# A change to a kernel

A Trainium2 kernel in raw Bass. Each change is traced through the code before it is run; then its result is given, and at the end why.

## The inputs

From the reference program:

~~~python
kernel_name = 'mk_metaformer_d1_conv_nchw256_r2_3c3033'
~~~

The reference program's inputs, by name, type and shape:

~~~text
x: float32 [1, 128, 40, 40]
L0_conv_w_qkv: float32 [384, 128]
L0_conv_b_qkv: float32 [384]
L0_conv_w_proj: float32 [128, 128]
L0_conv_b_proj: float32 [128]
L0_ffn_router_w: float32 [8, 128]
L0_ffn_w1: float32 [8, 128, 128]
L0_ffn_b1: float32 [8, 128]
L0_ffn_w2: float32 [8, 128, 128]
L0_ffn_b2: float32 [8, 128]
~~~

## The kernel

This version passes the check below. Parts that the changes do not touch are left out, as marked.

~~~python
from contextlib import ExitStack
import numpy as np
import concourse.bass as bass
from concourse import mybir
F32 = mybir.dt.float32
I32 = mybir.dt.int32
ALU = mybir.AluOpType
ACT = mybir.ActivationFunctionType
AX = mybir.AxisListType.X
C = 128
HEADS = 8
HC = C // HEADS
SZ = 40
L = SZ * SZ
K = 17
PAD = K // 2
K2 = K * K
PS = SZ + 2 * PAD
IMG = 3168
IMGP = PS + IMG
SLAB = (PS + 1) * K
NU = 9
FRONT, REAR = C - 1 - K, C - 1
GAP = REAR + FRONT
ZBUF = GAP + C * SLAB
NZK, NZV = 4, 4
SKEW = 1079
BIG = 1e30
Q = 400
NQ = L // Q
NB = 3
NC3 = 3 * C + K
KTW = NU * C + K
GW = 26
YP = SZ + 2 * 8 - 1
NCC = HC - 1
KH = SZ + 8
BOFF = 80
BW = 208
HB = C // 2
TKW = 216
NSPLIT = 4
KIMX = PS * (PS + 1)
NX = SZ + NCC - 1
GX = NX * (PS + 1)
GX0 = 21
XC = 4
NXC = SZ // XC
XE = XC * SZ
GROUPS = ((0, 4), (4, 8), (8, 12), (12, 15))
GIMG = (SZ - 1) * PS + SZ + NCC
TW = 32
NTW = C // TW
TS = TW // HC
NPS = TS + 1
PW, PL = 34, 8
PN = PL + PW * SZ + 4
NR = 23
E8 = 8
TT = 100
NT = L // TT
CT = Q // TT
PHASES = ((0,), (1,), (2, 3))
VGROUPS = 4
VD = (3, 3, 2, 2)
VQ = 8 * NCC
NATB = (7, 6, 7, 7)
PERMB = (0, 1, 2, 2)
CENB = (0, 1, 2, 7)
RNB = (4, 5, 4, 5)
SMALL = ((4, 0, 32), (1, 416, 424), (2, 400, 408))
COMBB = (4, 4, 2, 7)
YB = 3
BYPE = 3
NLINK = 17
def lanes():
    s = C - 1 - np.arange(C)
    co = 97 * s % C
    assert ((K2 * co) % C == s).all()
    return s, co, K2 * co // C
def consts():
# ... lines 82 to 109 left out
    t["edge_y"] = np.stack([yy & (p % 8 == a)[:, None] for a in range(8)], 1)
    j = np.arange(NPS)[None, None] + TS * (p[:, None, None] // TW)
    yy = y[None, :, None]
    t["slot_o"] = (p[:, None, None] >= HC * (j - 1) + yy % HC) & (p[:, None, None] < HC * j + yy % HC)
    t["row_of"] = np.arange(NR)[None] == (p // 8 + p % 8)[:, None]
    t["head_of"] = head[:, None] == p[None] % 8
    t["unperm"] = (HC * (p % 8) + p // 8)[:, None] == p[None]
    t["perm"] = t["unperm"].T
    t["slot_of"] = (np.arange(56)[None] - 24) == head[:, None]
    t["iota"] = np.broadcast_to(np.arange(8) - 8, (C, 8))
    off, at, parts = 0, {}, []
    for n, a in t.items():
        a = np.asarray(a, np.float32).reshape(C, -1)
        at[n] = (off, a.shape[1])
        off += a.shape[1]
        parts.append(a)
    return at, np.ascontiguousarray(np.concatenate(parts, 1))
CAT, CTAB = consts()
def touched_tile(u, i):
    top = 8 * u + TS * i + NPS - 2
    ys = [y for y in range(SZ) if 8 * u + TS * i - GW <= y + y // HC <= top]
    return (ys[0], ys[-1] + 1) if ys else None
EDGES = [x for x in range(SZ) if not PAD <= x < SZ - PAD]
def inner(x):
    return PAD <= x < SZ - PAD
def inner_until(x):
    return sum(inner(i) for i in range(x + 1))
# ... lines 137 to 148 left out
def turns(x):
    olds = [x - 2, x - 1] if x >= 2 else [x - 1]
    if len(olds) == 2 and olds[0] // K == olds[1] // K:
        return [("turn2", olds[0] % K, olds[0] // K)]
    return [("turn1", o % K, o // K) for o in olds]
def program(nc, x_in, wq_t, wqr_t, wk_t, wv_t, wp_t, bq_rot, bq_n, bkv, bproj, rw_t, w1, b1_t, w2, b2, ctab, out):
    with ExitStack() as ctx:
        def sb(name, cols, dt=F32):
            return ctx.enter_context(nc.sbuf_tensor(name, [C, cols], dt))
        def sem(name):
            return ctx.enter_context(nc.semaphore(name))
        def dram(name, n):
            return nc.dram_tensor(name, [n], F32, kind="Internal")
        def v(t, off, *dims, parts=C, p0=0):
            pitch = t[:].ap[0][0]
            return bass.AP(t[:].tensor, t[:].offset + p0 * pitch + off, [[pitch, parts]] + [list(d) for d in dims])
        def dv(t, off, *dims):
            return bass.AP(t[:].tensor, off, [list(d) for d in dims])
        con = sb("con", CTAB.shape[1])
        def cv(name, *dims, off=0, parts=C):
            o, n = CAT[name]
            return v(con, o + off, *(dims or [(1, n)]), parts=parts)
        kimg, vimg = sb("kimg", IMGP), sb("vimg", IMGP)
        xt, xln = sb("xt", 3 * NCC * SZ), sb("xln", NCC * XE)
        qrot, sbd = sb("qrot", SZ * YP), sb("sbd", SZ * YP)
        ebs = sb("ebs", L + 2 * NU * C)
        ebd, skb = ebs[:, 0:L], ebs[:, L:L + 2 * NU * C]
        wide = sb("wide", L + NX * SZ)
        frot = wide[:, 0:L]
        tok = frot
        att = [v(kimg, L + k * Q, (1, Q)) for k in range(NQ)]
        fin = [v(vimg, L + k * Q, (1, Q)) for k in range(NQ)]
        rn = [v(qrot, k * Q, (1, Q)) for k in range(NQ)]
        lg = wide[:, L:2 * L]
        dkx = wide[:, L:L + NX * SZ]
        qn = frot
        qb = [xln]
        qy = ebd
        den, rt = sb("den", SZ * NB), sb("rt", SZ * NB)
        uv = [sb(f"uv{i}", SLAB) for i in range(2)]
        sk = [skb[:, i * NU * C:(i + 1) * NU * C] for i in range(2)]
        zt = sb("zt", 3 * NU * C)
        slabs = sb("slabs", 2 * NU * C + 2 * KTW + 4 * 8 * KH + 2 * 8 * KH)
# ... lines 192 to 203 left out
        prb = sb("prb", 2 * L)
        pr = [prb[:, i * L:(i + 1) * L] for i in range(2)]
        kh = [prb[:, i * KTW:(i + 1) * KTW] for i in range(2)]
        kx = prb[:, 0:KIMX]
# ... lines 208 to 227 left out
        ps = ctx.enter_context(nc.psum_tensor("ps", [C, 8 * 512], F32))
        def bank(b, *dims, off=0, parts=C, p0=0):
            return v(ps, 512 * b + off, *dims, parts=parts, p0=p0)
        kimd, vimd = dram("kimd", (C + 2 * HC + 1) * KIMX), dram("vimd", (C + 2 * HC) * IMGP)
        qd = dram("qd", C * L)
        zsl = dram("zsl", (NZK + NZV) * ZBUF + GAP)
        frd = dram("frd", 2 * C * L)
        combd = dram("combd", E8 * L)
        names = """x_in w_q w_kv w_late consts const_set zero_img zero_buf gaps_in
            mean_ready centred sq_ready var_ready std_ready rstd_ready rstd_spread normed
            k_ready v_ready k_copied v_copied qn_ready qn_copied qn_out
            bq_scaled qy_ready qy_copied qr_ready qr_copied
            kx_zero kx_copied kx_out vim_out vim_in dk_ready gv_ready qb_zero kmul kadd
            zslab zt_ready zt_copied
            qhalf_in slab_copied w_ready inj_ready kt_half kt_turned scores_done shifted exps pt_done mask_ready masked inner_out
            kh_zero kh_copied eb_red av_done o_used fd_ready
            late_mats rot_first rot_out eb_perm eb_out vprod vprod_late vused vused_late rden rexp_ready r_nat rn_out att_nat
            xb_ready cen_ready cen_sq cen_out cen_var cen_std cen_rstd rstd_wide tokens logit_ready route second
            comb_t comb_copied h_ready comb_out c_ready gelu_done weighted y_done y_evac s_ready out_sent""".split()
        S = {n: sem(n) for n in names}
        zstored = [sem(f"zstored{i}") for i in range(2)]
        zskewed = [sem(f"zskewed{i}") for i in range(2)]
        stored = [sem(f"stored{i}") for i in range(2)]
        skewv = [sem(f"skewv{i}") for i in range(2)]
        gk_in = [sem(f"gk_in{i}") for i in range(2)]
        q_in = [sem(f"q_in{i}") for i in range(2)]
# ... lines 254 to 256 left out
        ZORDER = (0, 1, 2, 3)
        RROWS = ((0, 16, 0), (9, 32, 16), (25, 40, 39))
        TURNED = []
# ... lines 260 to 265 left out
        def zt_bank(n, g):
            return 4 + (3 * n + g) % 4
        def zrow(b):
            return b * ZBUF + GAP
        def store_slab(eng, b, src, done):
            eng.dma_start(dv(zsl, zrow(b), (SLAB, C), (1, SLAB)), src[:]).then_inc(done, 16)
        def load_skewed(eng, b, dst, off, done):
            eng.dma_start(v(dst, off, (1, SKEW)),
                          dv(zsl, zrow(b) - FRONT, (SLAB + 1, C), (1, SKEW))).then_inc(done, 16)
        def images_out(eng, img, d, done):
            eng.dma_start(dv(d, 0, (IMGP, C), (1, IMGP)), img[:]).then_inc(done, 16)
            eng.dma_start(dv(d, C * IMGP, (IMGP, 2 * HC), (1, IMGP)), v(img, 0, (1, IMGP), parts=2 * HC)).then_inc(done, 16)
        def images_in(eng, d, before, own, done):
            n = 8 * NCC
            eng.dma_start(v(before, 0, (1, GIMG), parts=n),
                          dv(d, (2 * HC + 1) * IMGP + 17 * PS + K + 1 - HC, (IMGP + 1, NCC), (HC * IMGP, 8), (1, GIMG))
                          ).then_inc(done, 16)
            eng.dma_start(v(own, 0, (1, GIMG), parts=n),
                          dv(d, K + 1 - HC, (IMGP + 1, NCC), (HC * IMGP, 8), (1, GIMG))).then_inc(done, 16)
        def edges_in(eng, part):
            a, n = ((0, GX0), (GX0, NX - GX0))[part]
            for dst, row in zip(gk[part], (2 * HC + 1, 0)):
                eng.dma_start(v(dst, 0, (1, n * (PS + 1)), parts=8 * NCC),
                              dv(kimd, row * KIMX + (K + 1 - HC + a) * (PS + 1), (KIMX + PS + 1, NCC), (HC * KIMX, 8),
                                 (1, n * (PS + 1)))).then_inc(gk_in[part], 16)
        def live(cc):
            return 8 * (NCC - cc)
        def vgroup(k, j):
            return sum(VD[:k]) + j
        def vlate(k, j):
            return sum(VGROUPS - n for n in VD[:k]) + j - VD[k]
        def members(j):
            return len(range(j, NCC, VGROUPS))
        def late_buf(n):
            return L * (n & 1)
        def weight_slab(k, e):
            return v(slabs, e * Q, (1, Q))
        def tiles_of(p):
            return CT * PHASES[p][0], CT * len(PHASES[p])
        def rt_(p, i, *dims):
            n = tiles_of(p)[1]
            return v(lg, (0, 300, 600)[p] + i * n * 8, *(dims or [(8, n), (1, 8)]), parts=TT)
        def comb_t(k):
            return v(pm[k // 2], k % 2 * Q, (1, Q), parts=E8)
        def comb_at(k):
            p = min(k, 2)
            return (0, 300, 600)[p] + 8 * (CT * k - tiles_of(p)[0])
        def rows_of(k):
            todo = []
            for g, (a, z, o) in enumerate(RROWS):
                lo, hi = max(a, 10 * k), min(z, 10 * k + 10)
                if lo < hi:
                    todo.append((g, lo, hi, SZ * (o + lo - a)))
            return todo
        def bands(x):
            full, split = halves_of(x)
            todo = []
            for dst, b, tiles in ((0, 0, [t for t in range(NB * NTW) if not full[t]]),
                                  (0, 1, [t for t in range(NB * NTW) if full[t]]), (1, 2, split)):
                for o in range(2):
                    own = tiles[o::2]
                    if own:
                        todo.append((dst, split[0] if dst else 0, own[0], len(own), b))
            return todo
        def bands_until(x):
            return sum(len(bands(i)) for i in range(x + 1))
        mm = nc.tensor.matmul
        def up_bank(k, e):
            return (1, 0, 5)[(E8 * (k - 1) + e) % 3] if k else (0, 5)[e & 1]
        @block.sync
        def _(sp):
# ... lines 337 to 350 left out
            def zk_store(n):
                sp.wait_ge(S["zslab"], n + 1)
                store_slab(sp, ZORDER[n], uv[n & 1], zstored[n & 1])
            def zk_load(n):
                sp.wait_ge(zstored[n & 1], 16 * (n // 2 + 1))
                if n >= 2:
                    sp.wait_ge(S["zt_ready"], 3 * (n - 1))
                load_skewed(sp, ZORDER[n], sk[n & 1], K * ZORDER[n], zskewed[n & 1])
            def q_load(c, g):
                if c < 2:
                    sp.wait_ge(S["qb_zero"], 2)
                    sp.wait_ge(S["qn_out"], 16)
                else:
                    sp.wait_ge(S["kmul"], XC * (c - 1))
                for cc in range(*GROUPS[g]):
                    n = NCC - cc
                    sp.dma_start(v(qb[c & 1], cc * XE, (1, XE), parts=8 * n),
                                 dv(qd, cc * L + c * XE, (0, n), (HC * L, 8), (1, XE))).then_inc(q_in[c & 1], 16)
# ... lines 369 to 394 left out
            def store(x):
                sp.wait_ge(S["slab_copied"], x + 1)
                if x >= NZV:
                    sp.wait_ge(skewv[x & 1], 16 * ((x - NZV) // 2 + 1))
                store_slab(sp, NZK + x % NZV, uv[x & 1], stored[x & 1])
            def load(x):
                sp.wait_ge(stored[x & 1], 16 * (x // 2 + 1))
                if x < 2:
                    sp.wait_ge(S["dk_ready"], 2)
                else:
                    sp.wait_ge(S["av_done"], x - 1)
                load_skewed(sp, NZK + x % NZV, sv[x & 1], 0, skewv[x & 1])
# ... lines 407 to 426 left out
                if i == SZ - 3:
                    sp.wait_ge(S["kt_turned"], 36)
                    sp.wait_ge(S["vim_out"], 32)
                    sp.wait_ge(S["kmul"], SZ)
                    images_in(sp, vimd, gv, gv_own, S["vim_in"])
            sp.wait_ge(S["gv_ready"], 1)
            sp.dma_start(v(w1s, 0, (C, E8), (1, C)), w1.rearrange("e d f -> d e f")).then_inc(S["w_late"], 16)
            sp.dma_start(v(w2s, 0, (C, E8), (1, C)), w2.rearrange("e d f -> d e f")).then_inc(S["w_late"], 16)
            def turn_out(a, z, done):
                for i in range(2):
                    sp.dma_start(dv(frd, i * C * L + a * Q, (L, C), (1, (z - a) * Q)), frot[:, a * Q:z * Q]).then_inc(done, 16)
            def turn_in(k):
                for y0, y1 in TURNED[k]:
                    r0 = K * y0 % C
                    sp.dma_start(v(sbd, y0 * SZ, (SZ, y1 - y0), (1, SZ)),
                                 dv(frd, r0 * L + y0 * SZ, (L, C), (K * L + SZ, y1 - y0), (1, SZ))).then_inc(nat_in[k], 16)
            sp.wait_ge(S["fd_ready"], SZ)
            turn_out(0, 1, S["rot_first"])
            turn_out(1, NQ, S["rot_out"])
            sp.wait_ge(S["inj_ready"], SZ)
            sp.wait_ge(S["rot_first"], 32)
            turn_in(0)
            sp.wait_ge(S["rot_out"], 32)
            for k in range(1, NQ):
                turn_in(k)
            def result(k):
                sp.wait_ge(S["y_evac"], k + 1)
                sp.dma_start(out[:, k * Q:(k + 1) * Q], fin[k]).then_inc(S["out_sent"], 16)
            result(0)
            sp.wait_ge(S["comb_copied"], NQ)
            sp.dma_start(dv(combd, 0, (Q, E8), (1, Q)), comb_t(NQ - 1)).then_inc(S["comb_out"], 16)
            sp.wait_ge(S["comb_out"], 16)
            sp.wait_ge(S["vused_late"], vlate(NQ - 1, VGROUPS - 1) + 1)
            sp.dma_start(v(slabs, 0, (1, E8 * Q)), dv(combd, 0, (0, C), (1, E8 * Q))).then_inc(weights_in, 16)
            for k in range(1, NQ):
                result(k)
            sp.wait_ge(S["out_sent"], 16 * NQ)
        @block.gpsimd
        def _(pool):
            gp = nc.gpsimd
            gp.memset(pm[0][:], 0.0).then_inc(S["zero_buf"], 1)
            gp.memset(kimg[:], 0.0).then_inc(S["zero_img"], 1)
            gp.memset(vimg[:], 0.0).then_inc(S["zero_img"], 1)
            pool.wait_ge(S["x_in"], 16 * NQ)
            pool.dma_start(con[:], ctab).then_inc(S["consts"], 16)
            gp.memset(pm[1][:], 0.0).then_inc(S["zero_buf"], 1)
            for i in range(2):
                gp.memset(sk[i][:], 0.0).then_inc(S["zero_buf"], 1)
            for i in range(2):
                gp.memset(v(sv[i], SKEW, (1, NU * C - SKEW)), 0.0).then_inc(S["zero_buf"], 1)
                gp.memset(v(kt[i], NU * C, (1, K)), 0.0).then_inc(S["zero_buf"], 1)
            gp.memset(qrot[:], 0.0).then_inc(S["zero_buf"], 1)
            gp.memset(sbd[:], 0.0).then_inc(S["zero_buf"], 1)
            pool.wait_ge(S["var_ready"], 1)
            gp.memset(kx, 0.0).then_inc(S["kx_zero"], 1)
            pool.wait_ge(S["qy_ready"], NQ)
            for i in range(2):
                gp.memset(qb[i][:], 0.0).then_inc(S["qb_zero"], 1)
            def spread(x):
                if x >= 2:
                    pool.wait_ge(S["scores_done"], NB * (x - 1))
                for dst, d0, a, n, b in bands(x):
                    gp.tensor_tensor(v((wb, wsplit)[dst][x & 1], TW * (a - d0), (2 * TW, n), (8, 4), (1, 8)),
                                     cv("band", (8, n), (K, 4), (1, 8), off=BOFF - 7 + x + 4 * a - HB * b),
                                     v((qrot, qhalf)[(a + b) & 1], x * YP + 4 * a, (8, n), (1, 4), (1, 8)), ALU.mult
                                     ).then_inc(S["w_ready"], 1)
            def boundary(x):
                pool.wait_ge(S["kadd"], x + 1)
                gp.tensor_tensor(v(inj[x & 1], 0, (8, KH), (1, 8)), cv("hot_of", (0, KH), (1, 8)),
                                 v(sbd, x * YP, (1, KH), (1, 8)), ALU.mult).then_inc(S["inj_ready"], 1)
            def mask(x):
                n = EDGES.index(x)
                if n >= 2:
                    pool.wait_ge(S["masked"], EDGES[n - 2] + 1)
                gp.tensor_tensor(v(mx[n & 1], 0, (SZ, 6), (1, SZ)), cv("rm", (SZ, 6), (1, SZ)),
                                 cv("cm", (SZ, 6), (0, SZ), off=x), ALU.mult).then_inc(S["mask_ready"], 1)
            def boundary_mul(x):
                c, xi = divmod(x, XC)
                pool.wait_ge(q_in[c & 1], 16 * NCC * (c // 2 + 1))
                if x >= 3:
                    pool.wait_ge(S["kadd"], x - 2)
                pool.wait_ge(S["kmul"], x)
                n = 8 * NCC
                gp.tensor_tensor(v(kprod[x % 3], 0, (1, NCC), (NCC, SZ), parts=n),
                                 v(qb[c & 1], xi * SZ, (XE, NCC), (1, SZ), parts=n),
                                 v(dkx, x * SZ, (SZ, NCC), (1, SZ), parts=n), ALU.mult).then_inc(S["kmul"], 1)
            pool.wait_ge(S["consts"], 16)
            pool.wait_ge(S["qr_copied"], NQ)
# ... lines 515 to 523 left out
            for i in range(SZ + 2):
                if i >= 1 and i + 1 < SZ:
                    pool.wait_ge(S["kt_turned"], i + 1)
                if 2 <= i + 1 < SZ:
                    spread(i + 1)
                if 2 <= i < SZ and not inner(i):
                    mask(i)
                if i + 3 < SZ:
                    boundary_mul(i + 3)
                if 2 <= i + 1 < SZ:
                    boundary(i + 1)
                if i == SZ - 1:
                    pool.wait_ge(S["vim_in"], 32)
                    gp.tensor_tensor(v(gv, 0, (1, GIMG), parts=8 * NCC), v(gv, 0, (1, GIMG), parts=8 * NCC),
                                     v(gv_own, 0, (1, GIMG), parts=8 * NCC), ALU.subtract).then_inc(S["gv_ready"], 1)
            def rexp_rows(k):
                if k == 0:
                    pool.wait_ge(S["rden"], 1)
                    pool.wait_ge(S["pt_done"], SZ)
                for g, lo, hi, at in rows_of(k):
                    last = gp.tensor_tensor(v(rexp, at, (SZ, hi - lo), (1, SZ)), v(rt, g, (0, hi - lo), (NB, SZ)),
                                            cv("row_of", (1, hi - lo), (0, SZ), off=lo - (HC * g - 7)), ALU.mult)
                last.then_inc(S["rexp_ready"], 1)
            def late_product(k, j):
                n, m = vlate(k, j), members(j)
                pool.wait_ge(S["eb_out"], k + 1)
                if n == 0:
                    pool.wait_ge(S["av_done"], SZ)
                    pool.wait_ge(S["gv_ready"], 1)
                if n >= 2:
                    pool.wait_ge(S["vused_late"], n - 1)
                src = v(scn, 2 * Q + k * Q, (0, m), (SZ, 10), (1, SZ), parts=VQ)
                gp.tensor_tensor(v(slabs, late_buf(n), (Q, m), (SZ, 10), (1, SZ), parts=VQ), src,
                                 v(gv, j + 10 * k * PS, (VGROUPS, m), (PS, 10), (1, SZ), parts=VQ), ALU.mult
                                 ).then_inc(S["vprod_late"], 1)
            def start_sum(k):
                pool.wait_ge(S["tokens"], k + 1)
                gp.tensor_tensor(fin[k], xt[:, k * Q:(k + 1) * Q], xln[:, k * Q:(k + 1) * Q], ALU.add
                                 ).then_inc(S["s_ready"], 1)
# ... lines 563 to 570 left out
            for k in range(NQ):
                start_sum(k)
        def norm_scalar(act, n0, src, dst, eps):
            for k in range(NQ):
                act.wait_ge(S["centred"], n0 + k + 1)
                nc.scalar.activation(dst[:, k * Q:(k + 1) * Q], src[:, k * Q:(k + 1) * Q], ACT.Square
                                     ).then_inc(S["sq_ready"], 1)
            act.wait_ge(S["var_ready"], n0 // NQ + 1)
            nc.scalar.activation(v(stat, 0, (1, NT), parts=TT), bank(0, (1, NT), parts=TT), ACT.Sqrt,
                                 bias=epst[0:TT, eps:eps + 1]).then_inc(S["std_ready"], 1)
# ... lines 581 to 591 left out
            def image(dst, b, ready, copied):
                act.wait_ge(S["zero_img"], b + 1)
                for k in range(NQ):
                    act.wait_ge(S[ready], k + 1)
                    nc.scalar.activation(v(dst, (PAD + 1 + 10 * k) * PS + PAD, (PS, 10), (1, SZ)),
                                         bank(k, (SZ, 10), (1, SZ)), ACT.Identity,
                                         bias=bk2[:, b:b + 1]).then_inc(S[copied], 1)
            def slab_of(img, x, dst):
                return nc.scalar.activation(v(dst, 0, (K, PS + 1), (1, K)), v(img, x, (PS, PS + 1), (1, K)), ACT.Copy)
            def zslab(n):
                act.wait_ge(S["k_copied"], NQ)
                if n >= 2:
                    act.wait_ge(zstored[n & 1], 16 * (n // 2))
                slab_of(kimg, K * ZORDER[n], uv[n & 1]).then_inc(S["zslab"], 1)
            def slab(x):
                if x < 2:
                    act.wait_ge(zstored[x & 1], 32)
                else:
                    act.wait_ge(stored[x & 1], 16 * (x // 2))
                slab_of(vimg, x, uv[x & 1]).then_inc(S["slab_copied"], 1)
# ... lines 612 to 618 left out
            def zt_copy(n):
                for g in range(3):
                    act.wait_ge(S["zt_ready"], 3 * n + g + 1)
                    w = (4, 4, 1)[g] * C
                    if ZORDER[n]:
                        dst = [v(zt, (ZORDER[n] - 1) * NU * C + 4 * g * C, (1, w))]
                    else:
                        dst = [v(kt[i], 4 * g * C, (1, w)) for i in range(2)]
                    for d in dst:
                        last = nc.scalar.activation(d, bank(zt_bank(n, g), (1, w)), ACT.Copy)
                    last.then_inc(S["zt_copied"], 1)
            zt_copy(0)
            zt_copy(1)
            def half_blocks(x):
                if x == 0:
                    act.wait_ge(S["zt_copied"], 3)
                    act.wait_ge(S["kx_out"], 32)
                else:
                    act.wait_ge(S["kt_turned"], x)
                a, b = kh[x & 1], kt[x & 1]
                nc.scalar.activation(v(a, 0, (1, KTW), parts=HB), v(b, 0, (1, KTW), parts=HB, p0=HB), ACT.Copy
                                     ).then_inc(S["kh_copied"], 1)
                nc.scalar.activation(v(a, 0, (1, KTW - C), parts=HB, p0=HB), v(b, C, (1, KTW - C), parts=HB), ACT.Copy
                                     ).then_inc(S["kh_copied"], 1)
            def exps(x):
                if x >= 2:
                    act.wait_ge(S["pt_done"], x - 1)
                for g in range(NB):
                    act.wait_ge(S["shifted"], NB * x + g + 1)
                    a = g * NC3
                    nc.scalar.activation(v(ex[x & 1], a, (1, NC3)), v(scn, (x & 1) * NB * NC3 + a, (1, NC3)), ACT.Exp,
                                         scale=-1.0, bias=lowest[:, NB * (x & 1) + g:NB * (x & 1) + g + 1],
                                         accum_out=den[:, NB * x + g:NB * x + g + 1]).then_inc(S["exps"], 1)
            def inner_rows(x):
                if inner(x):
                    act.wait_ge(S["pt_done"], x + 1)
                    act.wait_ge(S["av_done"], x - 1)
                    nc.scalar.activation(v(pm[x & 1], PL + HC * PW + 1, (PW, HC), (8, 3), (1, 8)),
                                         bank(3, (8, HC), (512, 3), (1, 8), off=56 + 8 * HC), ACT.Copy
                                         ).then_inc(S["inner_out"], 1)
# ... lines 659 to 672 left out
            def copy_eb(k):
                act.wait_ge(S["eb_perm"], k + 1)
                nc.scalar.activation(v(scn, 2 * Q + k * Q, (1, Q)), bank(PERMB[k], (1, Q)), ACT.Copy
                                     ).then_inc(S["eb_out"], 1)
            def copy_rn(k):
                act.wait_ge(S["r_nat"], k + 1)
                nc.scalar.activation(rn[k], bank(RNB[k], (1, Q)), ACT.Copy).then_inc(S["rn_out"], 1)
            def centred(k):
                act.wait_ge(S["cen_ready"], k + 1)
                if k == 1:
                    act.wait_ge(S["cen_var"], 1)
                nc.scalar.activation(sq[k], bank(CENB[k], (1, Q)), ACT.Square).then_inc(S["cen_sq"], 1)
                nc.scalar.activation(cen[k], bank(CENB[k], (1, Q)), ACT.Copy).then_inc(S["cen_out"], 1)
            def deviation(p):
                t0, n = tiles_of(p)
                act.wait_ge(S["cen_var"], PHASES[p][-1] + 1)
                nc.scalar.activation(v(stat, t0, (1, n), parts=TT), bank(SMALL[p][0], (1, n), off=SMALL[p][1], parts=TT),
                                     ACT.Sqrt, bias=epst[0:TT, 1:2]).then_inc(S["cen_std"], 1)
            def second(p):
                act.wait_ge(S["route"], NLINK * p + 8)
                n = tiles_of(p)[1]
                nc.scalar.activation(rt_(p, 8, (1, n)), rt_(p, 7, (1, n)), ACT.Tanh, scale=-0.5).then_inc(S["second"], 1)
            def gelu(k, e):
                t = E8 * k + e
                act.wait_ge(S["h_ready"], t + 1)
                if k:
                    act.wait_ge(S["weighted"], t - (E8 - 1))
                nc.scalar.activation(hb[e], bank(up_bank(k, e), (1, Q)), ACT.Gelu, bias=b1s[:, e:e + 1]
                                     ).then_inc(S["gelu_done"], 1)
            def copy_comb(k):
                act.wait_ge(S["comb_t"], k + 1)
                nc.scalar.activation(comb_t(k), bank(COMBB[k], (1, Q), parts=E8), ACT.Copy
                                     ).then_inc(S["comb_copied"], 1)
# ... lines 706 to 747 left out
        def norm_tensor(pe, n0, src, waits, between=lambda: None):
# ... lines 749 to 769 left out
        def _(pe):
# ... lines 771 to 796 left out
            def zturn(n):
                pe.wait_ge(zskewed[n & 1], 16 * (n // 2 + 1))
                for g in range(3):
                    if 3 * n + g >= 4:
                        pe.wait_ge(S["zt_copied"], 3 * n + g - 3)
                    for i in range((4, 4, 1)[g]):
                        last = nc.tensor.transpose(bank(zt_bank(n, g), (1, C), off=i * C),
                                                   v(sk[n & 1], (4 * g + i) * C, (1, C)), cv("ident", (1, C)))
                    last.then_inc(S["zt_ready"], 1)
# ... lines 806 to 823 left out
                    def score(i, n, w, first):
                        b = NTW * g + i + n
                        mm(bank(g, (1, NC3), parts=TW, p0=TW * i), w, v((kt, kh)[b & 1][x & 1], b // 2 * C, (1, NC3)),
                           start=first, stop=False, skip_group_check=True)
                    def join(i):
                        t = NTW * g + i
                        return mm(bank(g, (1, C), parts=TW, p0=TW * i), v(inj[x & 1], t * TW, (1, TW)),
                                  cv("unperm", (1, C)), start=False, stop=True, skip_group_check=True)
# ... lines 832 to 857 left out
            def products(x):
                pe.wait_ge(S["masked"], x + 1)
                pe.wait_ge(skewv[x & 1], 16 * (x // 2 + 1))
                if x >= 1:
                    pe.wait_ge(S["o_used"], x)
                parts = [(u, i, *touched_tile(u, i)) for u in range(NU) for i in range(NTW) if touched_tile(u, i)]
                for u, i, a, z in parts:
# ... lines 865 to 871 left out
            def eb_rows(k):
                pe.wait_ge(S["eb_red"], SZ)
                pe.wait_ge(S["shifted"], NB * SZ)
                if k == 3:
                    pe.wait_ge(S["vprod"], vgroup(3, 0))
                for p in range(2):
                    last = mm(bank(PERMB[k], (1, Q)), cv("perm"), v(ebs, p * L + k * Q, (1, Q)), start=(p == 0), stop=(p == 1))
                last.then_inc(S["eb_perm"], 1)
            def rn_rows(k):
                pe.wait_ge(S["masked"], SZ)
                pe.wait_ge(S["rexp_ready"], k + 1)
                if k >= 2:
                    pe.wait_ge(S["rn_out"], k - 1)
                todo = rows_of(k)
                for n, (g, lo, hi, at) in enumerate(todo):
                    last = mm(bank(RNB[k], (1, SZ * (hi - lo)), off=SZ * (lo - 10 * k)), cv("head_of"),
                              v(rexp, at, (1, SZ * (hi - lo))), start=(n == 0), stop=(n == len(todo) - 1),
                              skip_group_check=True)
                last.then_inc(S["r_nat"], 1)
            def turned_back(k):
                if k < 2:
                    pe.wait_ge(S["masked"], SZ)
                    pe.wait_ge(S["o_used"], SZ)
                else:
                    pe.wait_ge(S["att_nat"], (1, 3)[k - 2])
                pe.wait_ge(nat_in[k], 16 * len(TURNED[k]))
                mm(bank(NATB[k], (1, Q)), cv("perm"), v(sbd, k * Q, (1, Q)), start=True, stop=False, skip_group_check=True)
            def vsum(k, j):
                late = j >= VD[k]
                if late:
                    n = vlate(k, j)
                    pe.wait_ge(S["vprod_late"], n + 1)
                else:
                    n = vgroup(k, j)
                    pe.wait_ge(S["vprod"], n + 1)
                for m in range(members(j)):
                    n8 = live(j + VGROUPS * m)
                    src = v(slabs, late_buf(n) + m * Q, (1, Q), parts=n8) if late else v(pr[n & 1], m * Q, (1, Q), parts=n8)
                    last = mm(bank(NATB[k], (1, Q), parts=TW, p0=TW * m), cv("slot_of", (1, TW), off=24 - 8 * j, parts=n8), src,
                              start=False, stop=(j + VGROUPS * (m + 1) >= HC - 1 and j >= 2), skip_group_check=True)
                last.then_inc(S["vused_late" if late else "vused"], 1)
            def x_part(k):
                pe.wait_ge(S["xb_ready"], 1)
                pe.wait_ge(S["late_mats"], 4)
                if k < 3:
                    pe.wait_ge(S["vprod"], (VD[0], VD[0] + VD[1], sum(VD))[k])
                else:
                    pe.wait_ge(S["att_nat"], NQ)
                mm(bank(CENB[k], (1, Q)), mmat[:], xt[:, k * Q:(k + 1) * Q], start=True, stop=False, skip_group_check=True)
            def att_part(k):
                pe.wait_ge(S["att_nat"], k + 1)
                mm(bank(CENB[k], (1, Q)), wpm[:], att[k], start=False, stop=True, skip_group_check=True
                   ).then_inc(S["cen_ready"], 1)
            def variance(k):
                p = min(k, 2)
                pe.wait_ge(S["cen_sq"], k + 1)
                if k:
                    pe.wait_ge(S["cen_out"], k + 1)
                else:
                    pe.wait_ge(S["rn_out"], 3)
                for i in range(CT):
                    last = mm(bank(SMALL[p][0], (1, 1), off=SMALL[p][1] + CT * k + i - tiles_of(p)[0], parts=TT),
                              sq[k][:, i * TT:(i + 1) * TT], mean_w[:, 0:1], start=True, stop=True, skip_group_check=True)
                last.then_inc(S["cen_var"], 1)
            def rstd_rows(k):
                pe.wait_ge(S["cen_rstd"], min(k, 2) + 1)
                pe.wait_ge(S["cen_out"], k + 1)
                for i in range(CT):
                    last = nc.tensor.transpose(bank(CENB[k], (1, TT), off=i * TT), v(stat, NT + CT * k + i, (0, C), parts=TT),
                                               cv("ident", (1, TT), parts=TT))
                last.then_inc(S["rstd_wide"], 1)
            def logits(k):
                p = min(k, 2)
                pe.wait_ge(S["cen_std"], p + 1)
                pe.wait_ge(S["cen_out"], k + 1)
                for i in range(CT):
                    last = mm(bank(SMALL[p][0], (1, 8), off=SMALL[p][2] + 8 * (CT * k + i - tiles_of(p)[0]), parts=TT),
                              cen[k][:, i * TT:(i + 1) * TT], rw[:], start=True, stop=True, skip_group_check=True)
                last.then_inc(S["logit_ready"], 1)
            def up(k, e):
                t = E8 * k + e
                pe.wait_ge(S["tokens"], k + 1)
                if k == 0 and e == 1:
                    pe.wait_ge(S["rn_out"], NQ)
                if k == 0 and e >= 2:
                    pe.wait_ge(S["gelu_done"], e - 1)
                if k == 1 and e == 0:
                    pe.wait_ge(S["weighted"], E8)
                if t > E8:
                    pe.wait_ge(S["gelu_done"], t - 2)
                mm(bank(up_bank(k, e), (1, Q)), v(w1s, e * C, (1, C)), v(xln, k * Q, (1, Q)),
                   start=True, stop=True).then_inc(S["h_ready"], 1)
# ... lines 964 to 978 left out
            def comb_rows(k):
                pe.wait_ge(S["route"], NLINK * (min(k, 2) + 1))
                if k == 1:
                    pe.wait_ge(S["weighted"], E8)
                if k >= 2:
                    pe.wait_ge(S["tokens"], k + 1)
                for i in range(CT):
                    last = nc.tensor.transpose(bank(COMBB[k], (1, TT), off=TT * i, parts=E8),
                                               v(lg, comb_at(k) + E8 * i, (1, E8), parts=TT),
                                               cv("ident", (1, TT), parts=TT))
                last.then_inc(S["comb_t"], 1)
            def y_start(k):
                if k:
                    pe.wait_ge(S["y_evac"], k)
                pe.wait_ge(S["att_nat"], k + 1)
                mm(bank(YB, (1, Q)), wp[:], att[k], start=True, stop=False, skip_group_check=True)
            def y_bias(k):
                pe.wait_ge(S["comb_copied"], k + 1)
                mm(bank(YB, (1, Q)), v(b2s, 0, (1, C), parts=E8), comb_t(k),
                   start=False, stop=False, skip_group_check=True)
            def down(k, e):
                t = E8 * k + e
                pe.wait_ge(S["weighted"], t + 1)
                mm(bank(YB, (1, Q)), v(w2s, e * C, (1, C)), hw[e & 1], start=False, stop=(e == E8 - 1),
                   skip_group_check=True).then_inc(S["y_done"], 1)
            for i in range(SZ + 2):
                if i < SZ:
# ... lines 1006 to 1011 left out
                    turn_probs(i - 1)
                if i == SZ + 1:
                    eb_rows(0)
                if 0 <= i - 2 < SZ:
                    products(i - 2)
            eb_rows(1)
            eb_rows(2)
            rn_rows(0)
            rn_rows(1)
            turned_back(0)
            vsum(0, 0)
            vsum(0, 1)
            turned_back(1)
            vsum(0, 2)
            vsum(0, 3)
            x_part(0)
            rn_rows(2)
            vsum(1, 0)
            att_part(0)
            vsum(1, 1)
            rn_rows(3)
            variance(0)
            vsum(1, 2)
            rstd_rows(0)
            logits(0)
            vsum(1, 3)
            pe.wait_ge(S["w_late"], 16 * 7)
            up(0, 0)
            up(0, 1)
            turned_back(2)
            vsum(2, 0)
            x_part(1)
            y_start(0)
            spread(0, 0)
            comb_rows(0)
            y_bias(0)
            spread(0, 1)
            def step(k, e):
                t = E8 * k + e + (3 if k else 2)
                if t < E8 * NQ and (k or t < E8):
                    up(t // E8, t % E8)
                down(k, e)
                if k < BYPE and e + 2 < E8:
                    spread(k, e + 2)
            step(0, 0)
            att_part(1)
            vsum(2, 1)
            step(0, 1)
            variance(1)
            vsum(2, 2)
            step(0, 2)
            logits(1)
            rstd_rows(1)
            vsum(2, 3)
            step(0, 3)
            eb_rows(3)
            turned_back(3)
            step(0, 4)
            vsum(3, 0)
            vsum(3, 1)
            step(0, 5)
            vsum(3, 2)
            vsum(3, 3)
            step(0, 6)
            x_part(2)
            att_part(2)
            step(0, 7)
            x_part(3)
            att_part(3)
            for e in range(3):
                up(1, e)
            comb_rows(1)
            spread(1, 0)
# ... lines 1085 to 1108 left out
        def normalise(dve, n0, k, cen, dst):
            c = slice(k * Q, (k + 1) * Q)
            dve.wait_ge(S["rstd_spread"], n0 + k + 1)
            nc.vector.tensor_tensor(dst[:, c], cen[:, c], bank(4 + k, (1, Q)), ALU.mult).then_inc(S["normed"], 1)
        def norm_vector(dve, n0, src, cen, dst, chunks):
            for k in range(NQ):
                c = slice(k * Q, (k + 1) * Q)
                dve.wait_ge(S["mean_ready"], n0 + k + 1)
                nc.vector.tensor_tensor(cen[:, c], src[:, c], bank(k, (1, Q)), ALU.subtract).then_inc(S["centred"], 1)
            dve.wait_ge(S["std_ready"], n0 // NQ + 1)
            nc.vector.reciprocal(v(stat, NT, (1, NT), parts=TT), v(stat, 0, (1, NT), parts=TT)).then_inc(S["rstd_ready"], 1)
            for k in range(chunks):
                normalise(dve, n0, k, cen, dst)
        @block.vector
        def _(dve):
# ... lines 1124 to 1152 left out
            def edge_difference(part):
                a, z = ((0, GX0), (GX0, NX))[part]
                n = 8 * NCC
                dve.wait_ge(gk_in[part], 32)
                tt(v(dkx, a * SZ, (SZ, z - a), (1, SZ), parts=n),
                   v(gk[part][0], K, (PS + 1, z - a), (1, SZ), parts=n),
                   v(gk[part][1], 0, (PS + 1, z - a), (1, SZ), parts=n), ALU.subtract).then_inc(S["dk_ready"], 1)
            def boundary_add(x):
                dve.wait_ge(S["kmul"], x + 1)
                n = 8 * NCC
                nc.vector.tensor_reduce(v(sbd, x * YP + 7, (1, SZ), parts=n), v(kprod[x % 3], 0, (NCC, SZ), (1, NCC), parts=n),
                                        AX, ALU.add).then_inc(S["kadd"], 1)
# ... lines 1165 to 1179 left out
            def shift(x, g):
                dve.wait_ge(S["scores_done"], NB * x + g + 1)
                if x >= 2:
                    dve.wait_ge(S["exps"], NB * (x - 2) + g + 1)
                i = NB * (x & 1) + g
                nc.vector.tensor_tensor_reduce(v(scn, i * NC3, (1, NC3)), bank(g, (1, NC3)), cv("pos"), 1.0, 3e38,
                                               ALU.add, ALU.min, lowest[:, i:i + 1]).then_inc(S["shifted"], 1)
# ... lines 1187 to 1212 left out
            def pick_out(x):
                dve.wait_ge(S["av_done"], x + 1)
                if x >= 1:
                    dve.wait_ge(S["fd_ready"], x)
                tt(osel[:], bank(6, (1, NPS * SZ)), cv("slot_o"), ALU.mult).then_inc(S["o_used"], 1)
            def pick_sum(x):
                dve.wait_ge(S["o_used"], x + 1)
                nc.vector.tensor_reduce(v(frot, x, (SZ, SZ)), v(osel, 0, (NPS, SZ), (1, NPS)), AX, ALU.add
                                        ).then_inc(S["fd_ready"], 1)
# ... lines 1222 to 1233 left out
            for i in range(2):
                nc.vector.memset(v(kh[i], KTW - C, (1, C), parts=HB, p0=HB), 0.0).then_inc(S["kh_zero"], 1)
            dve.wait_ge(S["kh_zero"], 2)
            turn(1)
            dve.wait_ge(S["k_ready"], NQ)
            dve.wait_ge(S["v_ready"], NQ)
            dve.wait_ge(S["w_late"], 80)
            tt(mmat[:], cv("ident", (1, C)), mean_w[:], ALU.subtract).then_inc(S["late_mats"], 1)
            nc.vector.tensor_reduce(epst[:, 2:3], wp[:], AX, ALU.add).then_inc(S["late_mats"], 1)
            dve.wait_ge(S["late_mats"], 2)
            nc.vector.tensor_scalar(epst[:, 3:4], epst[:, 2:3], -1.0 / C, None, ALU.mult).then_inc(S["late_mats"], 1)
            dve.wait_ge(S["late_mats"], 3)
            nc.vector.tensor_scalar(wpm[:], wp[:], epst[:, 3:4], None, ALU.add).then_inc(S["late_mats"], 1)
            def product(k, j):
                n = vgroup(k, j)
                dve.wait_ge(S["eb_out"], k + 1)
                if n == 0:
                    dve.wait_ge(S["gv_ready"], 1)
                if n >= 2:
                    dve.wait_ge(S["vused"], n - 1)
                tt(v(pr[n & 1], 0, (Q, VGROUPS), (SZ, 10), (1, SZ), parts=VQ),
                   bank(PERMB[k], (0, VGROUPS), (SZ, 10), (1, SZ), parts=VQ),
                   v(gv, j + 10 * k * PS, (VGROUPS, VGROUPS), (PS, 10), (1, SZ), parts=VQ), ALU.mult).then_inc(S["vprod"], 1)
            for i in range(SZ + 3):
                if i == SZ + 2:
# ... lines 1259 to 1266 left out
                    turn(i + 2)
                if 0 <= i - 1 < SZ:
                    weigh(i - 1)
                if i == SZ:
                    dve.wait_ge(S["exps"], NB * SZ)
                    nc.vector.reciprocal(rt[:], den[:]).then_inc(S["rden"], 1)
                if i + 2 < SZ:
                    boundary_add(i + 2)
            def attend(k):
                dve.wait_ge(S["vused_late"], vlate(k, VGROUPS - 1) + 1)
                dve.wait_ge(S["rn_out"], k + 1)
                tt(att[k], bank(NATB[k], (1, Q)), rn[k], ALU.mult).then_inc(S["att_nat"], 1)
            def rstd(p):
                t0, n = tiles_of(p)
                dve.wait_ge(S["cen_std"], p + 1)
                nc.vector.reciprocal(v(stat, NT + t0, (1, n), parts=TT), v(stat, t0, (1, n), parts=TT)
                                     ).then_inc(S["cen_rstd"], 1)
            def norm(k):
                dve.wait_ge(S["rstd_wide"], k + 1)
                tt(xln[:, k * Q:(k + 1) * Q], cen[k], bank(CENB[k], (1, Q)), ALU.mult).then_inc(S["tokens"], 1)
            count = [0]
            def link(ins, last=False):
                count[0] += 1
                ins.then_inc(S["route"], 1)
                if not last:
                    dve.wait_ge(S["route"], count[0])
            red = lambda o, i, op: nc.vector.tensor_reduce(o, i, AX, op)
            def rcol(p, i, wide=False):
                n = tiles_of(p)[1]
                return v(lg, 1400 + 60 * p + i * n, (1, n), *([(0, 8)] if wide else []), parts=TT)
# ... lines 1297 to 1323 left out
            def weighted(k, e):
                t = E8 * k + e
                dve.wait_ge(S["gelu_done"], t + 1)
                if k < BYPE:
                    dve.wait_ge(S["c_ready"], t + 1)
                elif e == 0:
                    dve.wait_ge(weights_in, 16)
                if t >= 2:
                    dve.wait_ge(S["y_done"], t - 1)
                tt(hw[e & 1], hb[e], bank((6, 4)[e & 1], (1, Q)) if k < BYPE else weight_slab(k, e), ALU.mult
                   ).then_inc(S["weighted"], 1)
            def finish(k):
                dve.wait_ge(S["y_done"], E8 * (k + 1))
                dve.wait_ge(S["s_ready"], k + 1)
                tt(fin[k], fin[k], bank(YB, (1, Q)), ALU.add).then_inc(S["y_evac"], 1)
# ... lines 1339 to 1344 left out
            product(1, 2)
            norm(0)
            route_first(0)
            attend(1)
            route_rest(0)
            product(2, 0)
            weighted(0, 0)
            product(2, 1)
            weighted(0, 1)
            rstd(1)
            weighted(0, 2)
            norm(1)
            weighted(0, 3)
            attend(2)
            route_first(1)
            weighted(0, 4)
            product(3, 0)
            route_rest(1)
            weighted(0, 5)
            product(3, 1)
            weighted(0, 6)
            attend(3)
            weighted(0, 7)
            finish(0)
            rstd(2)
            weighted(1, 0)
            norm(2)
            weighted(1, 1)
            norm(3)
            weighted(1, 2)
            route_first(2)
# ... lines 1376 to 1384 left out
def kernel(x, L0_conv_w_qkv, L0_conv_b_qkv, L0_conv_w_proj, L0_conv_b_proj,
# ... lines 1386 to 1408 left out
    args = [nc.dram_tensor(n, list(a.shape), F32, kind="ExternalInput").ap() for n, a in arrays.items()]
    out = nc.dram_tensor("out", [C, L], F32, kind="ExternalOutput").ap()
# ... lines 1411 to 1414 left out
~~~

## The check

Each version is built for the chip and then run in the instruction-level simulator with its race detector on. The run must end, and the outputs must be finite and agree with the reference within bounds. A version can fail by a data race, a semaphore race, a deadlock, NaN or inf, wrong values, a read of memory that it has not written, or a refusal by the build. The simulator fills memory that was never written with NaN and refuses most reads of bytes that still belong to an earlier tile.

## Change 1, to the kernel above

~~~diff
--- before.py
+++ after.py
@@ -62,7 +62,7 @@
 CT = Q // TT
 PHASES = ((0,), (1,), (2, 3))
 VGROUPS = 4
-VD = (3, 3, 2, 2)
+VD = (3, 3, 3, 3)
 VQ = 8 * NCC
 NATB = (7, 6, 7, 7)
 PERMB = (0, 1, 2, 2)
@@ -116,6 +116,7 @@
     t["unperm"] = (HC * (p % 8) + p // 8)[:, None] == p[None]
     t["perm"] = t["unperm"].T
     t["slot_of"] = (np.arange(56)[None] - 24) == head[:, None]
+    t["alive"] = p[:, None] // 8 < NCC - np.arange(HC)[None]
     t["iota"] = np.broadcast_to(np.arange(8) - 8, (C, 8))
     off, at, parts = 0, {}, []
     for n, a in t.items():
@@ -179,6 +180,7 @@
         att = [v(kimg, L + k * Q, (1, Q)) for k in range(NQ)]
         fin = [v(vimg, L + k * Q, (1, Q)) for k in range(NQ)]
         rn = [v(qrot, k * Q, (1, Q)) for k in range(NQ)]
+        slots = [v(qrot, L + j * C, (1, C)) for j in range(VGROUPS)]
         lg = wide[:, L:2 * L]
         dkx = wide[:, L:L + NX * SZ]
         qn = frot
@@ -241,7 +243,7 @@
             zslab zt_ready zt_copied
             qhalf_in slab_copied w_ready inj_ready kt_half kt_turned scores_done shifted exps pt_done mask_ready masked inner_out
             kh_zero kh_copied eb_red av_done o_used fd_ready
-            late_mats rot_first rot_out eb_perm eb_out vprod vprod_late vused vused_late rden rexp_ready r_nat rn_out att_nat
+            late_mats slots_ready rot_first rot_out nat_done eb_perm eb_out vprod vprod_late vused vused_late rden rexp_ready r_nat rn_out att_nat
             xb_ready cen_ready cen_sq cen_out cen_var cen_std cen_rstd rstd_wide tokens logit_ready route second
             comb_t comb_copied h_ready comb_out c_ready gelu_done weighted y_done y_evac s_ready out_sent""".split()
         S = {n: sem(n) for n in names}
@@ -433,8 +435,8 @@
             sp.dma_start(v(w1s, 0, (C, E8), (1, C)), w1.rearrange("e d f -> d e f")).then_inc(S["w_late"], 16)
             sp.dma_start(v(w2s, 0, (C, E8), (1, C)), w2.rearrange("e d f -> d e f")).then_inc(S["w_late"], 16)
             def turn_out(a, z, done):
-                for i in range(2):
-                    sp.dma_start(dv(frd, i * C * L + a * Q, (L, C), (1, (z - a) * Q)), frot[:, a * Q:z * Q]).then_inc(done, 16)
+                sp.dma_start(dv(frd, a * Q, (L, C), (C * L, 2), (1, (z - a) * Q)),
+                             v(wide, a * Q, (0, 2), (1, (z - a) * Q))).then_inc(done, 16)
             def turn_in(k):
                 for y0, y1 in TURNED[k]:
                     r0 = K * y0 % C
@@ -444,9 +446,9 @@
             turn_out(0, 1, S["rot_first"])
             turn_out(1, NQ, S["rot_out"])
             sp.wait_ge(S["inj_ready"], SZ)
-            sp.wait_ge(S["rot_first"], 32)
+            sp.wait_ge(S["rot_first"], 16)
             turn_in(0)
-            sp.wait_ge(S["rot_out"], 32)
+            sp.wait_ge(S["rot_out"], 16)
             for k in range(1, NQ):
                 turn_in(k)
             def result(k):
@@ -533,6 +535,11 @@
                 if 2 <= i + 1 < SZ:
                     boundary(i + 1)
                 if i == SZ - 1:
+                    for j in range(VGROUPS):
+                        gp.tensor_tensor(v(qrot, L + j * C, (TW, VGROUPS), (1, TW)),
+                                         cv("slot_of", (0, VGROUPS), (1, TW), off=24 - 8 * j),
+                                         cv("alive", (VGROUPS, VGROUPS), (0, TW), off=j), ALU.mult
+                                         ).then_inc(S["slots_ready"], 1)
                     pool.wait_ge(S["vim_in"], 32)
                     gp.tensor_tensor(v(gv, 0, (1, GIMG), parts=8 * NCC), v(gv, 0, (1, GIMG), parts=8 * NCC),
                                      v(gv_own, 0, (1, GIMG), parts=8 * NCC), ALU.subtract).then_inc(S["gv_ready"], 1)
@@ -889,13 +896,9 @@
                               skip_group_check=True)
                 last.then_inc(S["r_nat"], 1)
             def turned_back(k):
-                if k < 2:
-                    pe.wait_ge(S["masked"], SZ)
-                    pe.wait_ge(S["o_used"], SZ)
-                else:
-                    pe.wait_ge(S["att_nat"], (1, 3)[k - 2])
                 pe.wait_ge(nat_in[k], 16 * len(TURNED[k]))
-                mm(bank(NATB[k], (1, Q)), cv("perm"), v(sbd, k * Q, (1, Q)), start=True, stop=False, skip_group_check=True)
+                mm(bank(NATB[k], (1, Q)), cv("perm"), v(sbd, k * Q, (1, Q)), start=False, stop=True, skip_group_check=True
+                   ).then_inc(S["nat_done"], 1)
             def vsum(k, j):
                 late = j >= VD[k]
                 if late:
@@ -904,11 +907,16 @@
                 else:
                     n = vgroup(k, j)
                     pe.wait_ge(S["vprod"], n + 1)
+                pe.wait_ge(S["slots_ready"], VGROUPS)
+                if j == 0 and k < 2:
+                    pe.wait_ge(S["masked"], SZ)
+                    pe.wait_ge(S["o_used"], SZ)
+                elif j == 0:
+                    pe.wait_ge(S["att_nat"], (1, 3)[k - 2])
                 for m in range(members(j)):
-                    n8 = live(j + VGROUPS * m)
-                    src = v(slabs, late_buf(n) + m * Q, (1, Q), parts=n8) if late else v(pr[n & 1], m * Q, (1, Q), parts=n8)
-                    last = mm(bank(NATB[k], (1, Q), parts=TW, p0=TW * m), cv("slot_of", (1, TW), off=24 - 8 * j, parts=n8), src,
-                              start=False, stop=(j + VGROUPS * (m + 1) >= HC - 1 and j >= 2), skip_group_check=True)
+                    src = v(slabs, late_buf(n) + m * Q, (1, Q)) if late else v(pr[n & 1], m * Q, (1, Q))
+                    last = mm(bank(NATB[k], (1, Q), parts=TW, p0=TW * m), slots[j][:, TW * m:TW * (m + 1)], src,
+                              start=(j == 0), stop=False, skip_group_check=True)
                 last.then_inc(S["vused_late" if late else "vused"], 1)
             def x_part(k):
                 pe.wait_ge(S["xb_ready"], 1)
@@ -1018,12 +1026,11 @@
             eb_rows(2)
             rn_rows(0)
             rn_rows(1)
-            turned_back(0)
             vsum(0, 0)
             vsum(0, 1)
-            turned_back(1)
             vsum(0, 2)
             vsum(0, 3)
+            turned_back(0)
             x_part(0)
             rn_rows(2)
             vsum(1, 0)
@@ -1035,10 +1042,10 @@
             rstd_rows(0)
             logits(0)
             vsum(1, 3)
+            turned_back(1)
             pe.wait_ge(S["w_late"], 16 * 7)
             up(0, 0)
             up(0, 1)
-            turned_back(2)
             vsum(2, 0)
             x_part(1)
             y_start(0)
@@ -1063,15 +1070,16 @@
             logits(1)
             rstd_rows(1)
             vsum(2, 3)
+            turned_back(2)
             step(0, 3)
             eb_rows(3)
-            turned_back(3)
             step(0, 4)
             vsum(3, 0)
             vsum(3, 1)
             step(0, 5)
             vsum(3, 2)
             vsum(3, 3)
+            turned_back(3)
             step(0, 6)
             x_part(2)
             att_part(2)
@@ -1273,7 +1281,7 @@
                 if i + 2 < SZ:
                     boundary_add(i + 2)
             def attend(k):
-                dve.wait_ge(S["vused_late"], vlate(k, VGROUPS - 1) + 1)
+                dve.wait_ge(S["nat_done"], k + 1)
                 dve.wait_ge(S["rn_out"], k + 1)
                 tt(att[k], bank(NATB[k], (1, Q)), rn[k], ALU.mult).then_inc(S["att_nat"], 1)
             def rstd(p):
@@ -1351,6 +1359,7 @@
             weighted(0, 0)
             product(2, 1)
             weighted(0, 1)
+            product(2, 2)
             rstd(1)
             weighted(0, 2)
             norm(1)
@@ -1363,6 +1372,7 @@
             weighted(0, 5)
             product(3, 1)
             weighted(0, 6)
+            product(3, 2)
             attend(3)
             weighted(0, 7)
             finish(0)
~~~

### Trace

1. The hunks in order.
   - `VD` becomes (3, 3, 3, 3), which shifts `vgroup`, `vlate`, and the waits derived from them.
   - `alive` adds 16 columns to `con`.
   - `slots` is a view of `qrot` from column 1600, four blocks of 128.
   - New semaphores `slots_ready` and `nat_done`.
   - `turn_out` becomes one DMA with a repeated source, and the waits on `rot_first` and `rot_out` become 16.
   - Pool builds the slots at i = 39.
   - `turned_back` loses its bank waits, no longer starts the sum, and increments `nat_done`.
   - `vsum` takes over the bank waits, reads 128 partitions, and starts at j = 0.
   - The PE order changes; `attend` waits on `nat_done`; `product(2, 2)` and `product(3, 2)` join the vector queue.

2. Counts. `vgroup(k, j)` = 3k + j, running 0 to 11. The late group is only j = 3, with `vlate(k, 3)` = k, 0 to 3. The weights DMA waits for `vlate(3, 3) + 1` = 4, the last late sum. `eb_rows(3)` waits for `vprod` 9, which is `product(2, 2)`, the last reader of bank 2 for k = 2. `x_part` waits for 3, 6 and 12; the last protects bank 2 from `product(3, 2)`. The pool calls of `late_product` are left out; whether they follow `VD` cannot be read here.

3. Offsets in `product` for j = 2: the largest `gv` index is 14 + 39·56 + 39 = 2237, and `GIMG` is 2184 + 40 + 15 = 2239. The output fills 4·400 = 1600 columns of `pr`. Both fit.

4. Do the slots have the right values? `slot_of` starts at 24 − 8j, from 24 down to 0, and 32 columns end at 56 at most. `alive` is read at j + 4m, at most 15 of 16 columns. The entry is 1 where p // 8 < 15 − cc, which is p < 8(15 − cc), the old `live(cc)`. The product therefore reproduces the old truncated stationary operand, with zeros in rows beyond it. The consts were awaited by pool before the loop.

5. Do the slots overwrite live `qrot` bytes? The tensor has 40·55 = 2200 columns and the slots take 1600 to 2111. `rn` ends at 1600. `spread(39)` reads from 2145; `spread(38)` reads from 2090, which overlaps block j = 3. At i = 39 pool first runs `mask(39)`: n = 15, `EDGES[13]` = 37, so it waits for `masked` 38. The mask of x = 37 follows the turned probabilities of 37, which the PE loop runs at i = 38, after the scores of 38 as far as the loop's shape shows; those consume `w_ready` of `spread(38)`. Its reads are then complete. Ordered, with the reservation that the score lines are left out.

6. The DMA in `turn_out`. Source dims are 128 partitions, (0, 2), (1, n); destination dims are (1600, 128), (204800, 2), (1, n). Shapes agree, and each destination element is named once. The Trainium skill's DMA page allows a repeating source. One DMA gives 16, matching the new waits. No printed wait for 32 remains; a left-out one would stall, but none is shown.

7. The accumulation. For k = 0, `vsum(0, 0)` has four members, one per 32-partition quadrant, each with `start=True` on 400 columns. The bits of all four quadrants become set. j = 1 and 2 add to four quadrants, j = 3 to three, then `turned_back` adds over 128 partitions with `stop=True`. By the Trainium skill's PSUM page `first_mm` clears one bank in the written quadrants only, so the four starts do not damage each other. The sum has the same terms as before.

8. Bank reuse. `vsum(0, 0)` and `vsum(1, 0)` wait for `masked` and `o_used` 40; `vsum(2, 0)` waits for `att_nat` 1 and `vsum(3, 0)` for 3, the previous readers of bank 7. `turned_back` follows in PE order. `attend(k)` waits for `nat_done` k + 1, after the final write.

9. Deadlock?
   - `product(2, 2)`, n = 8, needs `vused` 7, which is `vsum(2, 0)`, before `step(0, 0)`. PE meets `vsum(2, 2)` after `step(0, 1)`, when `weighted(0, 1)` has run; the product is next on the vector queue.
   - `attend(2)` needs `turned_back(2)`, which precedes `step(0, 3)`.
   - `product(3, 2)`, n = 11, needs `vused` 10, which is `vsum(3, 0)`. It sits behind `weighted(0, 6)`, which needs `up(0, 6)`, `spread(0, 6)` and `y_done` 5, all issued in `step(0, 4)`. PE reaches `vsum(3, 2)` after `step(0, 5)`, so it can be met.
   - `attend(3)` waits for `turned_back(3)`, ahead of `step(0, 6)` and dependent on no later weighted product. No cycle appears.

10. Who wrote partitions 120 to 127 of the moving operands? Products write `VQ` = 120 partitions; `vsum` now reads 128. The zero stationary rows cancel finite bytes, not NaN. Late: `slabs` columns up to 2799 lie in `kt[0]` and `kt[1]` (0 to 2337, filled by `zt_copy` and memset) and `sv[0]` (from 2338, filled by the skewed DMA and memset on all partitions). Written and finite.

11. The same for `pr`. `gp.memset(kx, 0.0)` covers 56·57 = 3192 columns on all partitions; `prb` has 3200. `kh` ends at 2338. An odd n with m = 3, such as `vsum(0, 1)`, reads `pr[1]` columns 1200 to 1599, that is, up to 3199 of `prb`. Are the last eight columns of partitions 120 to 127 ever written? The memset waits for `var_ready`, which points to the early squares lying in `prb`; were they in `pr[1]`, all its columns would hold finite numbers. Whether they lie in `pr[0]` or `pr[1]` is in left-out lines. This remains open.

12. Weighing. Counts, banks, accumulation and queue order hold in the printed lines. The riskiest new access is the 128-partition read of `pr[1]`: the `kx` memset supplies all but eight columns, and the early norm's squares probably supply those. Were they unwritten, NaN times zero would reach the outputs. No printed line establishes the fault, so the forecast is a pass, with that reservation.

Verdict before the run: it passes the check (chance of passing: 64 in 100).

### Result

The version read memory that it had not written, or went out of bounds.

~~~text
RuntimeError: Attempt to read data for sbuf tensor prb (id: 29) accessed memory that's partially uninitialized
~~~

## Trying a fix

Step 11 found this fault: the message names `prb`, partially uninitialized, which fits columns 3192 to 3199 of partitions 120 to 127. A repair can write them before `vsum` reads `pr[1]`; widening the Pool memset does so under its existing wait.

~~~diff
--- before.py
+++ after.py
@@ -481,5 +481,5 @@
             gp.memset(sbd[:], 0.0).then_inc(S["zero_buf"], 1)
             pool.wait_ge(S["var_ready"], 1)
-            gp.memset(kx, 0.0).then_inc(S["kx_zero"], 1)
+            gp.memset(prb[:], 0.0).then_inc(S["kx_zero"], 1)
             pool.wait_ge(S["qy_ready"], NQ)
             for i in range(2):
~~~

The memset now covers all 3200 columns on 128 partitions, so the zero rows of `slots` meet finite values everywhere in `pr`. The semaphore count and the space total stay the same. The eight added columns could race with an unseen early user, which is unlikely. A larger risk is a second fault that this read hid, in the left-out `late_product` calls or the `slots` bytes. A pass is likely. Chance of passing: 82 in 100.

The patched version passed the check.

The run confirms that defining all of `prb` ends the refused read and that no second fault stood behind it in the simulator; the patched version was not run on a chip. The patch cures the fault and keeps the whole change, with no new wait. A separate memset of the last eight columns from `KIMX` on should also serve, if it is ordered after any earlier use of them and before `product` first writes `pr[1]` (not run). The message names only `prb`; since the patch adds a write of the last eight columns alone, the two runs together show that no left-out line had filled them.

## Why change 1 failed

The deciding rule is the check's: no read of memory that the version has not written. Zero rows in the stationary operand do not exempt the matching rows of the moving operand. Before the change, `parts=n8` kept each read of `pr` within at most 120 partitions, all of them written by `product`.

On a chip the rows meet zeros from `alive`, so finite leftovers vanish. A leftover NaN or infinity could still reach the bank (not run).

The trace in hindsight. Step 11 reached the exact bytes and then left them open; step 12 turned that into a pass: "the early norm's squares probably supply those". That was assumed from the wait on `var_ready`, which suggests at most that something used `prb` earlier, not that it filled `pr[1]`. Step 12 also expected unwritten columns to show as NaN in the outputs; the run stopped at the read itself, which the check counts as a failure of its own.

The printed lines leaned the other way: every printed writer of partitions 120 to 127 ends before column 3192. The old reads stayed below partition 120, so the passing kernel gave no evidence that those eight columns were ever written there.

The counts and queue order in steps 2, 3 and 9 hold. Step 10's layout of `slabs` was inferred, not read from a printed line; the patched version's pass shows no unwritten read there. The reservations about left-out lines in steps 2, 5 and 6 likewise met no fault in that run.

To carry over. When a change widens a matmul's moving operand to partitions that zero weights are meant to cancel, add up to the last column what has been written in those partitions; a memset through a view such as `kx` may stop short of the buffer it lies in.
